# A change to a kernel

A Trainium2 kernel in raw Bass for eight cores. Each change is traced through the code before it is run; then its result is given, and at the end why.

## The inputs

From the reference program:

~~~python
kernel_name = 'mk_seq_postln_d1_jaxref_1024_6d45a6'
def setup_inputs(seed: int = 0):
    np.random.seed(seed)
    _w = jnp.asarray
    def _L0_attn_setup():
        import jax, jax.numpy as jnp
        import numpy as np
        B, S, D = (4, 2048, 1024)
        key = jax.random.key(seed)
        k1, k2 = jax.random.split(key)
        x = jax.random.normal(k1, (B, S, D), dtype=jnp.float32)
        W = jax.random.normal(k2, (2 * D, D), dtype=jnp.float32) * 0.02
        return {'x': x, 'W': W}
    _L0_attn_in = _L0_attn_setup()
    def _L0_ffn_setup():
        import jax, jax.numpy as jnp
        import numpy as np
        D_IN, D_HID = (1024, 4096)
        def _ternary(key, shape):
            return jax.random.randint(key, shape, -1, 2).astype(jnp.float32)
        def _tlin(x, w, s):
            return jnp.einsum('bsi,oi->bso', x, w) * s
        key = jax.random.key(seed)
        ks = jax.random.split(key, 12)
        inv = lambda fan: 1.0 / np.sqrt(fan).astype(np.float32)
        return {'x': jax.random.normal(ks[0], (4, 2048, D_IN), dtype=jnp.float32), 'w1_w': _ternary(ks[1], (D_HID, D_IN)), 'w1_s': jax.random.uniform(ks[2], (D_HID,), dtype=jnp.float32) * inv(D_IN), 'w2_w': _ternary(ks[3], (D_HID, D_IN)), 'w2_s': jax.random.uniform(ks[4], (D_HID,), dtype=jnp.float32) * inv(D_IN), 'h1_w': _ternary(ks[5], (D_HID, D_HID)), 'h1_s': jax.random.uniform(ks[6], (D_HID,), dtype=jnp.float32) * inv(D_HID), 'h2_w': _ternary(ks[7], (D_HID, D_HID)), 'h2_s': jax.random.uniform(ks[8], (D_HID,), dtype=jnp.float32) * inv(D_HID), 'w3_w': _ternary(ks[9], (D_IN, D_HID)), 'w3_s': jax.random.uniform(ks[10], (D_IN,), dtype=jnp.float32) * inv(D_HID)}
    _L0_ffn_in = _L0_ffn_setup()
    _d = {
        "L0_attn_x": _L0_attn_in["x"],
        "L0_attn_W": _L0_attn_in["W"],
        "L0_ffn_w1_w": _L0_ffn_in["w1_w"],
        "L0_ffn_w1_s": _L0_ffn_in["w1_s"],
        "L0_ffn_w2_w": _L0_ffn_in["w2_w"],
        "L0_ffn_w2_s": _L0_ffn_in["w2_s"],
        "L0_ffn_h1_w": _L0_ffn_in["h1_w"],
        "L0_ffn_h1_s": _L0_ffn_in["h1_s"],
        "L0_ffn_h2_w": _L0_ffn_in["h2_w"],
        "L0_ffn_h2_s": _L0_ffn_in["h2_s"],
        "L0_ffn_w3_w": _L0_ffn_in["w3_w"],
        "L0_ffn_w3_s": _L0_ffn_in["w3_s"],
    }
    _x0 = _d["L0_attn_x"]
    _d["L0_attn_x"] = jax.random.normal(jax.random.fold_in(jax.random.key(seed), 1), (2, 8192, 1024), dtype=_x0.dtype)
    del _x0
    return _d
~~~

## The kernel

This version passes the check below. Parts that the changes do not touch are left out, as marked.

~~~python
import ml_dtypes
import numpy as np
import concourse.bass as bass
import concourse.mybir as mybir
from concourse.bass_utils import run_bass_kernel_spmd
F32 = mybir.dt.float32
BF16 = mybir.dt.bfloat16
Act = mybir.ActivationFunctionType
Alu = mybir.AluOpType
AX = mybir.AxisListType
D = 1024
S = 8192
NSLOT = 16
NEG_BIG = -3.0e38
TAB_LNEXP = 6
TAB_SILU = 18
TAB_GELU = 10
KB1 = 1024
ITEMS = [[m for m in range(NSLOT) if m >= 2 * j] for j in range(8)]
PAIRS = [(j, m) for j, ms in enumerate(ITEMS) for m in ms]
NPAIR = len(PAIRS)
LAST_PAIR = [max(p for p in range(NPAIR) if PAIRS[p][0] == j) for j in range(8)]
FIRST = [j == 0 for j, m in PAIRS]
DIAG = [j == m // 2 for j, m in PAIRS]
HALVES = [1 if (DIAG[p] and PAIRS[p][1] % 2 == 0) else 2 for p in range(NPAIR)]
PREV = [max([q for q in range(p) if PAIRS[q][1] == PAIRS[p][1]], default=-1) for p in range(NPAIR)]
UPD = [sum(not f for f in FIRST[:p]) for p in range(NPAIR + 1)]
FIN = [sum(DIAG[:p]) for p in range(NPAIR + 1)]
FINAL_PAIR = [p for p in range(NPAIR) if DIAG[p]]
BLOCKS = [4 * h for h in HALVES]
BY_DMA = [n // 2 if p >= 4 and PAIRS[p][0] < 6 else 0 for p, n in enumerate(BLOCKS)]
NPB = 4
LAG = 3
PT_DMAS = [sum(BY_DMA[x] for x in range(p % NPB, p + 1, NPB)) for p in range(NPAIR)]
PIECES = ([("xq", 1, o, o + 2) for o in (0, 2, 4, 6)]
          + [("xq", q, o, o + 4) for q in (2, 3) for o in (0, 4)]
          + [(k, 2 * j + c, h) for j in range(8) for k in ("xt", "xk") for c in (0, 1) for h in (0, 1)]
          + [("wv", q) for q in range(4)])
NX = len(PIECES)
PIECES += [x for t in range(2) for x in (
    [("up", t, c) for c in range(32)]
    + [("h", t, g, i, q) for g in range(2) for i in range(16) for q in range(4)]
    + [("dn", t, oh, ch) for oh in range(2) for ch in range(8)])]
AT = {x: n for n, x in enumerate(PIECES)}
NLD = 8
NRAW = 3
KEPT = [x[0] == "dn" and x[2] == 1 and x[3] >= 4 for x in PIECES]
RING = [n for n in range(NX, len(PIECES)) if not KEPT[n]]
RING_AT = {n: k for k, n in enumerate(RING)}
DOWN_MM = 8 * 12 + 8
NEGM_C, ALPHA_C, RS_C = 0, NPAIR, 2 * NPAIR
NMT_C = 3 * NPAIR
L_C = NMT_C + 4
LINV_C = L_C + 16
BN_C = LINV_C + 16
MV_C = BN_C + 12 * 8
LNV_C = MV_C + 2 * 16
RSTD_C = LNV_C + 16
NB_C = RSTD_C + 16
EPS_C = NB_C + 16
ST_COLS = (EPS_C + 2 + 7) // 8 * 8
M5, M4, M3, M2, M1, M7, M6 = range(7)
W_FORM = [("add", 2), ("raw", 1), ("raw", 2), ("add", 0), ("add", 1), ("sub", 1), ("sub", 0)]
PLACE = [(0, 1, 2, 3), (0, 4, 5, 3)]
A12, A11, A22, A21 = range(4)
A_FORM = [("raw", A22), ("sub", 1), ("sub", 0), ("raw", A11), ("add", 1), ("add", 2), ("add", 0)]
PLAIN = (16, 48)
PLAIN_TILES = [((2, A12), (3, A22)), ((0, A11), (1, A21)), ((2, A11), (3, A21)), ((0, A12), (1, A22))]
def products(r):
    return 4 if r in PLAIN else 7
def forms_before(r):
    return r - sum(1 for x in PLAIN if x < r)
def piece_count(w):
    r, q = divmod(w, 4)
    return 4 * sum(products(x) for x in range(r)) + (q + 1) * products(r)
UP7 = tuple(range(3, 30, 2))
def seven_before(g):
    t, c = divmod(g, 32)
    return t * len(UP7) + sum(1 for x in UP7 if x < c)
def up_count(g):
    return 2 * g + 5 * seven_before(g)
def gates(g):
    return g + seven_before(g)
UP_BASE = [0]
for _c in range(31):
    UP_BASE.append(UP_BASE[-1] + (8 if _c in UP7 else 4))
UP_BEFORE = {}
_last = {}
for _c in range(32):
    for _j in range(7 if _c in UP7 else 4):
        UP_BEFORE[_c, _j] = _last.get((UP_BASE[_c] + _j) % 8)
    for _j in range(7 if _c in UP7 else 4):
        _last[(UP_BASE[_c] + _j) % 8] = (_c, _j)
SUB_AT = [max(2 * i + 1, 10 + i) if i < 15 else 31 for i in range(16)]
FORMS_AT = {61: 0, 62: 1, 64: 2, 65: 3}
SCL_O = 0
ST_O = 512
IDB_O = ST_O + 4 * ST_COLS
RQ_O = IDB_O + 256
A_O = RQ_O + 32 * KB1
B_O = A_O + 64 * KB1
C_O = B_O + 64 * KB1
W_O = C_O + 16 * KB1
SUM_O = W_O + 4 * KB1 * NRAW
TMP_O = SUM_O + 10 * KB1
END_O = TMP_O + 6 * KB1
class KB:
    def __init__(self):
        nc = bass.Bass("TRN2", target_bir_lowering=False)
        self.nc = nc
        def din(name, shape, dtype=F32):
            return nc.dram_tensor(name, shape, dtype, kind="ExternalInput").ap()
        self.d_xq = din("xqfm", [4, 2, 128, 4, 512])
        self.d_xt = din("xkt", [16, 2, 128, 4, 512])
        self.d_xk = din("xk", [16, 2, 128, 2, 1024])
        self.d_xqtok = din("xqtok", [NSLOT, 128, 1024])
        self.d_wk = din("wk", [4, 128, 2, 1024])
        self.d_wv = din("wv", [4, 128, 2, 1024])
        self.d_up = din("wblk", [32, 128, 4, 4, 128])
        self.d_h = (din("h1t", [16, 4, 128, 4, 4, 128]), din("h2t", [16, 4, 128, 4, 4, 128]))
        self.d_dn = din("w3t", [2, 8, 128, 4, 512])
        self.d_scl = din("scales", [128, 4, 32])
        self.d_s3 = din("s3bl", [128, 1024])
        self.d_id = din("identf", [128, 128])
        self.d_dm = din("dmaskin", [128, 512], BF16)
        self.outd = nc.dram_tensor("out", [NSLOT, 128, 1024], F32, kind="ExternalOutput").ap()
        self.d_x1r = nc.dram_tensor("x1rows", [128, NSLOT, 1024], BF16, kind="Internal").ap()
        self.ps = nc.alloc_psum_tensor("ps", [128, 4096], F32).ap()
        self.pst = []
        for b in range(4, 8):
            nc.psum_base = b
            self.pst.append(nc.alloc_psum_tensor(f"pst{b}", [128, 1024], BF16).ap())
        arena = nc.alloc_sbuf_tensor("arena", [128, END_O], mybir.dt.uint8)
        base = nc.lookup_mloc(arena).addr
        def at(name, off, shape, dtype):
            return nc.alloc_sbuf_tensor_at(name, shape, dtype, offset=base + off).ap()
# ... lines 137 to 160 left out
        self.z = at("z", RQ_O, [128, 8, 1024], F32)
        self.psb = [at(f"psb{i}", (C_O + 2 * i * KB1) if i < 3 else SUM_O, [128, 1024], BF16) for i in range(NPB)]
        self.ptb = [at(f"ptb{i}", (C_O + 6 * KB1 if i < 2 else SUM_O - 2 * KB1) + 2 * i * KB1, [128, 1024], BF16)
                    for i in range(NPB)]
        self.dm = at("dm", C_O + 10 * KB1, [128, 512], BF16)
        self.idf = at("idf", C_O + 11 * KB1, [128, 128], F32)
# ... lines 167 to 177 left out
        names = (
            "small eps first0 first1 first2 first3 first4 first5 first6 first7 first_v first_a cast_id ld0 ld1 ld2 ld3 ld4 ld5 ld6 ld7 q_mm q_ev_a q_ev_v "
            "s_mm t_mm o_mm rmax negm alpha expd pt_ev pt_dma0 pt_dma1 pt_dma2 pt_dma3 acc lsum linv norm "
            "xq_ld0 xq_ld1 f_t f_pt f_mm f_y f_bn f_mv f_lnv f_rstd f_nb f_x1 xt_mm xt_ev rows_st late x1_ld "
            "up_mm ucopied ucomb usum xform silu gate fadd0 fsub0 fadd1 fsub1 wsum h_mm copied comb gelu dn_mm z_mul z_add z_bn z_mv z_lnv z_rstd z_nb z_last z_out store").split()
        self.s = {n: nc.alloc_semaphore(name=n) for n in names}
    def load_table(self, e, idx):
        e.add_instruction(mybir.InstLoadActFuncSet(
            name=self.nc.get_next_instruction_name(), act_func_set_id=idx, ins=[], outs=[]))
    def col(self, c, n=1):
        return self.st[:, c:c + n]
# ... lines 189 to 203 left out
    def wait_cast(self, e, x):
        n = AT[x]
        e.wait_ge(self.s[f"ld{n % NLD}"], 16 * (n // NLD + 1))
    def weights(self, x):
        n = AT[x]
        return self.wl[x[3] - 4] if KEPT[n] else self.wb[RING_AT[n] % NRAW]
    def wait_weight_used(self, e, x):
        s = self.s
        if x[0] == "up":
            e.wait_ge(s["up_mm"], up_count(32 * x[1] + x[2] + 1))
        elif x[0] == "h":
            e.wait_ge(s["h_mm"], piece_count(128 * x[1] + 64 * x[2] + 4 * x[3] + x[4]))
        else:
            e.wait_ge(s["dn_mm"], DOWN_MM * x[1] + 8 * (8 * x[2] + x[3] + 1))
    def sync_program(self, e):
        s = self.s
        for o in range(8):
# ... lines 221 to 223 left out
            e.dma_start(out=self.wkf[o][:], in_=self.d_wk[o // 2][:, o % 2, :]).then_inc(s[f"first{o}"], 16)
        for p in range(NPAIR):
            if not BY_DMA[p]:
                continue
            e.wait_ge(s["expd"], p + 1)
            if p >= NPB:
                e.wait_ge(s["o_mm"], p - NPB + 1)
            for q in range(BLOCKS[p] - BY_DMA[p], BLOCKS[p]):
                e.dma_start(out=self.ptb[p % NPB][:, q * 128:(q + 1) * 128],
                            in_=self.psb[p % NPB][:, q * 128:(q + 1) * 128],
                            transpose=True).then_inc(s[f"pt_dma{p % NPB}"], 16)
        for m in range(NSLOT):
            e.wait_ge(s["f_x1"], m + 1)
# ... lines 237 to 249 left out
                if q < 7:
                    e.wait_ge(s["z_out"], 7 * t + q + 1)
                else:
                    e.wait_ge(s["z_last"], t + 1)
                e.dma_start(out=self.outd[8 * t + q], in_=self.z[:, q, :]).then_inc(s["store"], 16)
        e.wait_ge(s["store"], 16 * NSLOT)
    def gpsimd_program(self, e):
        s = self.s
        for n, x in enumerate(PIECES):
            src = self.piece(x)
            if n >= NLD:
                e.wait_ge(s[f"ld{n % NLD}"], 16 * (n // NLD))
            k = x[0]
            if k == "xq":
                dst = self.xqb[:, x[1], x[2]:x[3], :]
                if n == 0:
                    e.wait_ge(s["first5"], 32)
            elif k == "xt":
                dst = self.rxt[x[1] % 4][:, 4 * x[2]:4 * x[2] + 4, :]
                src = src.rearrange("p (a f) -> p a f", a=4)
                if x == ("xt", 1, 0):
                    e.wait_ge(s["first_v"], 16)
                    e.wait_ge(s["first_a"], 8)
                if x[1] >= 4:
                    e.wait_ge(s["s_mm"], LAST_PAIR[x[1] // 2 - 2] + 1)
            elif k == "xk":
                dst = self.rxk[x[1] % 4][:, 2 * x[2]:2 * x[2] + 2, :]
                src = src.rearrange("p (a f) -> p a f", a=2)
                if x[1] >= 4:
                    e.wait_ge(s["o_mm"], LAST_PAIR[x[1] // 2 - 2] + 1)
            elif k == "wv":
                e.wait_ge(s["norm"], 4)
                dst = self.wvb[:, 2 * x[1]:2 * x[1] + 2, :]
                src = src.rearrange("p (a f) -> p a f", a=2)
            else:
                dst = self.weights(x)[:]
                if KEPT[n]:
                    e.wait_ge(s["h_mm"], piece_count(128 * x[1] + 127))
                elif RING_AT[n] >= NRAW:
                    self.wait_weight_used(e, PIECES[RING[RING_AT[n] - NRAW]])
            e.dma_start(out=dst, in_=src).then_inc(s[f"ld{n % NLD}"], 16)
    def first_differences(self, e, t, i):
        s = self.s
        e.wait_ge(s["gate"], gates(32 * t + 2 * i + 2))
        if t == 0:
            e.wait_ge(s["rows_st"], 16 * NSLOT)
        else:
            e.wait_ge(s["store"], 16 * 8)
        e.tensor_sub(out=self.fsub[:, :, i, :], in0=self.hid[:, 0:2, i, :], in1=self.hid[:, 2:4, i, :]
                     ).then_inc(s["fsub0"], 1)
    def wait_second_forms(self, e, t, i):
        s = self.s
        e.wait_ge(s["h_mm"], piece_count(128 * t + 60 + i // 4))
        e.wait_ge(s["gelu"], 4 * (32 * t + i + 1))
    def second_differences(self, e, t, i):
        s = self.s
        place = PLACE[1]
        self.wait_second_forms(e, t, i)
        e.tensor_sub(out=self.fsub[:, 0, i, :], in0=self.hid[:, place[A12], i, :], in1=self.hid[:, place[A22], i, :]
                     ).then_inc(s["fsub1"], 1)
        e.tensor_sub(out=self.fsub[:, 1, i, :], in0=self.hid[:, place[A11], i, :], in1=self.hid[:, place[A21], i, :]
                     ).then_inc(s["fsub1"], 1)
    def scores(self, e, p):
        s, ps = self.s, self.ps
        j, m = PAIRS[p]
        b0 = 2 * (p % 2)
        if p == 0:
            e.wait_ge(s["q_ev_a"], 16)
            e.wait_ge(s["q_ev_v"], 16)
            e.wait_ge(s["cast_id"], 1)
        if p >= 2:
            e.wait_ge(s["expd"], p - 1)
        for h in range(HALVES[p]):
            self.wait_cast(e, ("xt", 2 * j + h, 1))
            masked = DIAG[p] and h == HALVES[p] - 1
            for dk in range(8):
                i = e.matmul(ps[:, (b0 + h) * 512:(b0 + h + 1) * 512], self.qp[:, m, dk, :],
                             self.rxt[(2 * j + h) % 4][:, dk, :], start=(dk == 0), stop=(dk == 7 and not masked))
            if masked:
                i = e.matmul(ps[:, (b0 + h) * 512:(b0 + h + 1) * 512], self.idb[:], self.dm[:],
                             start=False, stop=True)
        i.then_inc(s["s_mm"], 1)
    def transposes(self, e, p):
        s = self.s
        e.wait_ge(s["expd"], p + 1)
        if p >= 2:
            e.wait_ge(s["pt_ev"], p - 1)
        for q in range(BLOCKS[p] - BY_DMA[p]):
            i = e.transpose(self.pst[2 + p % 2][:, q * 128:(q + 1) * 128],
                            self.psb[p % NPB][:, q * 128:(q + 1) * 128], self.idb[:])
        i.then_inc(s["t_mm"], 1)
    def values(self, e, p):
        s, ps = self.s, self.ps
        j, m = PAIRS[p]
        e.wait_ge(s["pt_ev"], p + 1)
        if p >= 1:
            e.wait_ge(s["acc"], p)
        nk = 4 * HALVES[p]
        for h in range(HALVES[p]):
            self.wait_cast(e, ("xk", 2 * j + h, 1))
        for oh in range(2):
            for k in range(nk):
                if oh == 0 and k == nk - BY_DMA[p]:
                    e.wait_ge(s[f"pt_dma{p % NPB}"], 16 * PT_DMAS[p])
                i = e.matmul(ps[:, (4 + oh) * 512:(5 + oh) * 512], self.ptb[p % NPB][:, k * 128:(k + 1) * 128],
                             self.rxk[(2 * j + k // 4) % 4][:, k % 4, oh * 512:(oh + 1) * 512],
                             start=(k == 0), stop=(k == nk - 1))
        i.then_inc(s["o_mm"], 1)
    def x1_transposes(self, e, m):
        s = self.s
        e.wait_ge(s["f_x1"], m + 1)
        if m >= 2:
            e.wait_ge(s["xt_ev"], m - 1)
        for dd in range(8):
            i = e.transpose(self.pst[m % 2][:, dd * 128:(dd + 1) * 128],
                            self.x1[:, m, dd * 128:(dd + 1) * 128], self.idb[:])
        i.then_inc(s["xt_mm"], 1)
    def px_transposes(self, e, m):
        s = self.s
        e.wait_ge(s["norm"], m + 1)
        if m >= 2:
            e.wait_ge(s["f_pt"], m - 1)
        for dd in range(8):
            i = e.transpose(self.pst[2 + m % 2][:, dd * 128:(dd + 1) * 128],
                            self.px[:, m, dd * 128:(dd + 1) * 128], self.idb[:])
        i.then_inc(s["f_t"], 1)
    def tensor_program(self, e):
        s, ps = self.s, self.ps
        for qc in range(2):
            for o in range(8):
                if qc == 0:
                    e.wait_ge(s["first_v"], 2 * o + 2)
                    e.wait_ge(s["first_a"], o + 1)
                else:
                    self.wait_cast(e, ("xq", 1, o // 2 * 2, o // 2 * 2 + 2))
                for i in range(8):
                    if qc == 1 and o == 0:
                        e.wait_ge(s["q_ev_v" if i % 2 else "q_ev_a"], i // 2 + 1)
                    x = e.matmul(ps[:, i * 512:(i + 1) * 512], self.wkb[:, o, i * 128:(i + 1) * 128],
                                 self.xqb[:, qc, o, :], start=(o == 0), stop=(o == 7))
                    if o == 7:
                        x.then_inc(s["q_mm"], 1)
        for qc in range(2, 4):
            self.wait_cast(e, ("xq", qc, 0, 4))
            self.wait_cast(e, ("xq", qc, 4, 8))
            for i in range(8):
                e.wait_ge(s["q_ev_v" if i % 2 else "q_ev_a"], 4 * (qc - 1) + i // 2 + 1)
                for o in range(8):
                    x = e.matmul(ps[:, i * 512:(i + 1) * 512], self.wkb[:, o, i * 128:(i + 1) * 128],
                                 self.xqb[:, qc, o, :], start=(o == 0), stop=(o == 7))
                x.then_inc(s["q_mm"], 1)
        for k in range(NPAIR + LAG):
            if k < NPAIR:
                self.scores(e, k)
            if 1 <= k <= NPAIR:
                self.transposes(e, k - 1)
            if k == NPAIR + LAG - 1:
                e.wait_ge(s["pt_ev"], NPAIR - 1)
                self.px_transposes(e, 0)
            if k >= LAG:
                self.values(e, k - LAG)
        e.wait_ge(s["pt_ev"], NPAIR)
        for m in range(NSLOT):
            if m + 1 < NSLOT:
                self.px_transposes(e, m + 1)
            e.wait_ge(s["f_pt"], m + 1)
            if m == 0:
                self.wait_cast(e, ("wv", 3))
                e.wait_ge(s["expd"], NPAIR)
            if m >= 2:
                e.wait_ge(s["f_y"], m - 1)
            for oh in range(2):
                b = 2 * (m % 2) + oh
                for dd in range(8):
                    i = e.matmul(ps[:, b * 512:(b + 1) * 512], self.pxt[m % 2][:, dd, :],
                                 self.wvb[:, dd, oh * 512:(oh + 1) * 512], start=(dd == 0), stop=(dd == 7))
            i.then_inc(s["f_mm"], 1)
            if 4 <= m < 12:
                if m == 4:
                    e.wait_ge(s["acc"], NPAIR)
                self.x1_transposes(e, m - 4)
        for t in range(2):
            for c in range(32):
                g = 32 * t + c
                self.wait_cast(e, ("up", t, c))
                if c == 0 and t == 0:
                    e.wait_ge(s["xt_ev"], 8)
                    e.wait_ge(s["f_y"], NSLOT)
                elif c == 0:
                    e.wait_ge(s["x1_ld"], 16 * 64)
                    e.wait_ge(s["z_mul"], 12)
                elif c == 1 and t == 0:
                    e.wait_ge(s["f_pt"], 16)
                elif c == 1:
                    e.wait_ge(s["z_mul"], 16)
                self.up_products(e, t, c)
            for g in range(2):
                for i in range(16):
                    for q in range(4):
                        self.seven_products(e, t, g, i, q)
            for oh in range(2):
                for ch in range(8 if oh == 0 else 4):
                    self.wait_cast(e, ("dn", t, oh, ch))
                    if oh == 0:
                        e.wait_ge(s["gelu"], 4 * (32 * t + 16 + 2 * ch + 2))
                    for tc in range(8):
                        if ch == 0 and oh == 0:
                            self.wait_bank(e, 7 * 32 * (t + 1) + tc)
                        elif ch == 0:
                            e.wait_ge(s["z_mul"], 16 * t + tc + 1)
                        self.last_products(e, t, oh, ch, tc).then_inc(s["dn_mm"], 1)
            for tc in range(8):
                for ch in range(4, 8):
                    if tc == 0:
                        self.wait_cast(e, ("dn", t, 1, ch))
                    x = self.last_products(e, t, 1, ch, tc)
                x.then_inc(s["dn_mm"], 1)
    def last_products(self, e, t, oh, ch, tc):
        wt = self.weights(("dn", t, oh, ch)).rearrange("p (a f) -> p a f", a=4)
        for dl in range(4):
            h = self.hid[:, 2 * (dl % 2) + tc // 4, 2 * ch + dl // 2, :]
            x = e.matmul(self.ps[:, tc * 512:(tc + 1) * 512], h[:, (tc % 4) * 128:(tc % 4 + 1) * 128], wt[:, dl, :],
                         start=(ch == 0 and dl == 0), stop=(ch == 7 and dl == 3))
        return x
    def up_bank(self, c, j):
        b = (UP_BASE[c] + j) % 8
        return self.ps[:, b * 512:(b + 1) * 512]
    def wait_up_bank(self, e, t, c, j):
        s = self.s
        before = UP_BEFORE[c, j]
        if before is None:
            return
        x, i = before
        g = 32 * t + x
        f = seven_before(g)
        if x not in UP7:
            e.wait_ge(s["silu" if i < 2 else "gate"], gates(g) + 1)
            return
        if i in (M5, M4, M3):
            e.wait_ge(s["ucopied"], 3 * f + i + 1)
        if i in (M3, M2, M1, M7, M6):
            e.wait_ge(s["ucomb"], 8 * f + {M3: 2, M2: 6, M1: 7, M7: 5, M6: 8}[i])
    def up_products(self, e, t, c):
        s = self.s
        raw = self.weights(("up", t, c)).rearrange("p (b k f) -> p b k f", b=4, k=4)
        if c not in UP7:
            for w in range(2):
                for dd in range(8):
                    for th in range(2):
                        if dd == 0:
                            self.wait_up_bank(e, t, c, 2 * w + th)
                        i = e.matmul(self.up_bank(c, 2 * w + th), raw[:, (2, 0)[w] + dd % 2, dd // 2, :],
                                     self.x1fm[:, dd, th * 512:(th + 1) * 512], start=(dd == 0), stop=(dd == 7))
                i.then_inc(s["up_mm"], 1)
            return
        e.wait_ge(s["usum"], 2 * seven_before(32 * t + c) + 2)
        e.wait_ge(s["xform"], 8 * (t + 1))
        for j in range(7):
            self.wait_up_bank(e, t, c, j)
            wk, wi = W_FORM[j]
            wf = {"raw": raw, "add": self.wadd[0], "sub": self.wsub[0]}[wk]
            ak, ai = A_FORM[j]
            for k in range(4):
                if ak == "raw":
                    x = self.x1fm[:, 2 * k + (ai in (A21, A22)), (ai in (A11, A21)) * 512:(ai in (A11, A21)) * 512 + 512]
# ... lines 515 to 539 left out
    def seven_products(self, e, t, g, i, q):
        s, ps = self.s, self.ps
        hp = 128 * t + 64 * g + 4 * i + q
        raw = self.weights(("h", t, g, i, q)).rearrange("p (b k f) -> p b k f", b=4, k=4)
# ... lines 544 to 558 left out
        for j in range(7):
# ... lines 560 to 571 left out
            for k in range(4):
                x = e.matmul(ps[:, (n % 8) * 512:(n % 8 + 1) * 512], wf[:, wi, k, :], af[:, ai, 4 * q + k, :],
                             start=(q == 0 and k == 0), stop=(q == 3 and k == 3))
            x.then_inc(s["h_mm"], 1)
    def plain_products(self, e, r, q, raw, place):
        s = self.s
        for j in range(4):
            if q == 0:
                self.wait_bank(e, 7 * r + j)
            for b, (wi, ai) in enumerate(PLAIN_TILES[j]):
                for k in range(4):
                    x = e.matmul(self.bank(r, j), raw[:, wi, k, :], self.hid[:, place[ai], 4 * q + k, :],
                                 start=(q == 0 and k == 0 and b == 0), stop=(q == 3 and k == 3 and b == 1))
            x.then_inc(s["h_mm"], 1)
    def bank(self, r, j):
        b = (7 * r + j) % 8
        return self.ps[:, b * 512:(b + 1) * 512]
    def wait_product(self, e, r, j):
        e.wait_ge(self.s["h_mm"], piece_count(4 * r + 3) - products(r) + j + 1)
    def scale_result(self, e, t, oh, tc):
        s = self.s
        zz = self.z[:, tc, oh * 512:(oh + 1) * 512]
        e.wait_ge(s["dn_mm"], DOWN_MM * t + (56 if oh == 0 else 96) + tc + 1)
        e.tensor_mul(out=zz, in0=self.ps[:, tc * 512:(tc + 1) * 512],
                     in1=self.s3[:, oh * 512:(oh + 1) * 512]).then_inc(s["z_mul"], 1)
    def sum_result(self, e, t, oh, tc):
        s = self.s
        k = 16 * t + 8 * oh + tc
        zz = self.z[:, tc, oh * 512:(oh + 1) * 512]
        e.wait_ge(s["z_mul"], k + 1)
        e.tensor_add(out=zz, in0=zz, in1=self.x1r[:, tc, oh * 512:(oh + 1) * 512]).then_inc(s["z_add"], 1)
        e.wait_ge(s["z_add"], k + 1)
        e.bn_stats(out=self.col(BN_C + 12 * tc + 6 * oh, 6), in_=zz).then_inc(s["z_bn"], 1)
    def weight_sums(self, e, t, hp):
        s = self.s
        g, i, q = hp // 64, hp // 4 % 16, hp % 4
        raw = self.weights(("h", t, g, i, q)).rearrange("p (b k f) -> p b k f", b=4, k=4)
        self.wait_cast(e, ("h", t, g, i, q))
        if hp >= 2:
            before = hp - 2
            while (32 * t + before // 4) in PLAIN:
                before -= 2
            e.wait_ge(s["h_mm"], piece_count(128 * t + before))
        e.tensor_add(out=self.wadd[hp % 2][:], in0=raw[:, 0:3], in1=raw[:, 1:4]).then_inc(s["wsum"], 1)
        e.tensor_sub(out=self.wsub[hp % 2][:], in0=raw[:, 0:2], in1=raw[:, 2:4]).then_inc(s["wsum"], 1)
    def up_sums(self, e, t, c):
        s = self.s
        raw = self.weights(("up", t, c)).rearrange("p (b k f) -> p b k f", b=4, k=4)
        self.wait_cast(e, ("up", t, c))
        if c - 2 in UP7:
            e.wait_ge(s["up_mm"], up_count(32 * t + c - 1))
        e.tensor_add(out=self.wadd[0][:], in0=raw[:, 0:3], in1=raw[:, 1:4]).then_inc(s["usum"], 1)
        e.tensor_sub(out=self.wsub[0][:], in0=raw[:, 0:2], in1=raw[:, 2:4]).then_inc(s["usum"], 1)
# ... lines 625 to 642 left out
    def wait_up(self, e, g, j):
        e.wait_ge(self.s["up_mm"], up_count(g) + j + 1)
# ... lines 645 to 653 left out
        e.wait_ge(s["ucomb"], 8 * f + 1)
        e.tensor_add(out=ta[:], in0=self.up_bank(c, M3), in1=ta[:]).then_inc(s["ucomb"], 1)
        self.wait_up(e, g, M2)
        e.tensor_sub(out=tb[:], in0=self.up_bank(c, M2), in1=tb[:]).then_inc(s["ucomb"], 1)
        self.wait_up(e, g, M1)
        e.tensor_sub(out=tc[:], in0=self.up_bank(c, M1), in1=tc[:]).then_inc(s["ucomb"], 1)
        self.wait_up(e, g, M7)
        e.wait_ge(s["ucomb"], 8 * f + 4)
        e.tensor_sub(out=tc[:], in0=tc[:], in1=self.up_bank(c, M7)).then_inc(s["ucomb"], 1)
        e.wait_ge(s["ucopied"], 3 * f + 3)
        e.tensor_sub(out=td[:], in0=td[:], in1=self.up_bank(c, M2)).then_inc(s["ucomb"], 1)
        e.wait_ge(s["ucomb"], 8 * f + 6)
        e.tensor_add(out=td[:], in0=td[:], in1=self.up_bank(c, M1)).then_inc(s["ucomb"], 1)
        self.wait_up(e, g, M6)
        e.wait_ge(s["ucomb"], 8 * f + 7)
        e.tensor_add(out=td[:], in0=td[:], in1=self.up_bank(c, M6)).then_inc(s["ucomb"], 1)
        s2 = self.scl[:, 1, c:c + 1]
        e.wait_ge(s["silu"], gates(g) + 2)
        e.scalar_tensor_tensor(out=self.hid[:, 2 * (c % 2) + 1, c // 2, :], in0=tb[:], scalar=s2, in1=tc[:],
                               op0=Alu.mult, op1=Alu.mult).then_inc(s["gate"], 1)
        e.wait_ge(s["ucomb"], 8 * f + 8)
        e.scalar_tensor_tensor(out=self.hid[:, 2 * (c % 2), c // 2, :], in0=td[:], scalar=s2, in1=ta[:],
                               op0=Alu.mult, op1=Alu.mult).then_inc(s["gate"], 1)
    def combine(self, e, t, r):
        s = self.s
        a, b, c = self.tmp
        f = forms_before(r)
        e.wait_ge(s["copied"], 3 * f + 2)
        if r >= 1:
            e.wait_ge(s["gelu"], 4 * r - 1)
        e.tensor_add(out=c[:], in0=b[:], in1=a[:]).then_inc(s["comb"], 1)
        self.wait_product(e, r, M3)
        e.wait_ge(s["comb"], 8 * f + 1)
        e.tensor_add(out=a[:], in0=self.bank(r, M3), in1=a[:]).then_inc(s["comb"], 1)
        self.wait_product(e, r, M2)
        e.tensor_sub(out=b[:], in0=self.bank(r, M2), in1=b[:]).then_inc(s["comb"], 1)
        self.wait_product(e, r, M1)
        e.wait_ge(s["comb"], 8 * f + 1)
        e.tensor_sub(out=c[:], in0=self.bank(r, M1), in1=c[:]).then_inc(s["comb"], 1)
        self.wait_product(e, r, M7)
        e.wait_ge(s["comb"], 8 * f + 4)
        e.tensor_sub(out=c[:], in0=c[:], in1=self.bank(r, M7)).then_inc(s["comb"], 1)
        e.wait_ge(s["copied"], 3 * f + 3)
        e.tensor_sub(out=a[:], in0=a[:], in1=self.bank(r, M2)).then_inc(s["comb"], 1)
        e.wait_ge(s["comb"], 8 * f + 6)
        e.tensor_add(out=a[:], in0=a[:], in1=self.bank(r, M1)).then_inc(s["comb"], 1)
        self.wait_product(e, r, M6)
        e.wait_ge(s["comb"], 8 * f + 7)
        e.tensor_add(out=a[:], in0=a[:], in1=self.bank(r, M6)).then_inc(s["comb"], 1)
    def first_sums(self, e, t, i):
        s = self.s
        e.wait_ge(s["gate"], gates(32 * t + 2 * i + 2))
        e.tensor_add(out=self.fadd[:, :, i, :], in0=self.hid[:, 0:3, i, :], in1=self.hid[:, 1:4, i, :]
                     ).then_inc(s["fadd0"], 1)
    def second_sums(self, e, t, i):
        s = self.s
        self.wait_second_forms(e, t, i)
        for k, (u, v) in enumerate(((A12, A11), (A11, A22), (A22, A21))):
            e.tensor_add(out=self.fadd[:, k, i, :], in0=self.hid[:, PLACE[1][u], i, :],
                         in1=self.hid[:, PLACE[1][v], i, :]).then_inc(s["fadd1"], 1)
    def vector_program(self, e):
        s, ps = self.s, self.ps
        e.memset(self.eps4, 2.5e-6).then_inc(s["eps"], 1)
        e.memset(self.eps1, 1.0e-5).then_inc(s["eps"], 1)
        for o in range(8):
            e.wait_ge(s[f"first{o}"], 32)
            e.tensor_copy(out=self.xqb[:, 0, o, :], in_=self.xqf[o][:]).then_inc(s["first_v"], 1)
            e.tensor_copy(out=self.wkb[:, o, 0:512], in_=self.wkf[o][:, 0:512]).then_inc(s["first_v"], 1)
        for qc in range(4):
            if qc == 2:
                e.wait_ge(s["small"], 16 * 3)
                e.tensor_copy(out=self.idb[:], in_=self.idf[:]).then_inc(s["cast_id"], 1)
            for i in (1, 3, 5, 7):
                e.wait_ge(s["q_mm"], qc * 8 + i + 1)
                e.tensor_copy(out=self.qp[:, 4 * qc:4 * qc + 4, i, :],
                              in_=ps[:, i * 512:(i + 1) * 512].rearrange("p (a f) -> p a f", a=4)
                              ).then_inc(s["q_ev_v"], 1)
        for k in range(NPAIR + LAG):
            if k < NPAIR:
                j, m = PAIRS[k]
                w = 512 * HALVES[k]
                b0 = 2 * (k % 2)
                src = ps[:, b0 * 512:b0 * 512 + w]
                e.wait_ge(s["s_mm"], k + 1)
                if FIRST[k]:
                    e.reduce_max(out=self.col(NEGM_C + k), in_=src, axis=AX.X, negate=True).then_inc(s["negm"], 1)
                else:
                    nmt = self.col(NMT_C + k % 4)
                    e.reduce_max(out=nmt, in_=src, axis=AX.X, negate=True).then_inc(s["rmax"], 1)
                    e.wait_ge(s["rmax"], UPD[k] + 1)
                    e.tensor_scalar(out=self.col(NEGM_C + k), in0=nmt, scalar1=self.col(NEGM_C + PREV[k]),
                                    scalar2=None, op0=Alu.min).then_inc(s["negm"], 1)
            if k >= LAG:
                p = k - LAG
                j, m = PAIRS[p]
                src = ps[:, 4 * 512:6 * 512]
                e.wait_ge(s["o_mm"], p + 1)
                e.wait_ge(s["expd"], p + 1)
                if FIRST[p]:
                    e.tensor_copy(out=self.oacc[:, m, :], in_=src).then_inc(s["acc"], 1)
                else:
                    al = self.col(ALPHA_C + p)
                    e.wait_ge(s["acc"], PREV[p] + 1)
                    e.scalar_tensor_tensor(out=self.oacc[:, m, :], in0=self.oacc[:, m, :], scalar=al, in1=src,
                                           op0=Alu.mult, op1=Alu.add).then_inc(s["acc"], 1)
                    lp = self.col(L_C + m) if not FIRST[PREV[p]] else self.col(RS_C + PREV[p])
                    if UPD[p] >= 1:
                        e.wait_ge(s["lsum"], UPD[p])
                    e.scalar_tensor_tensor(out=self.col(L_C + m), in0=lp, scalar=al, in1=self.col(RS_C + p),
                                           op0=Alu.mult, op1=Alu.add).then_inc(s["lsum"], 1)
                if DIAG[p]:
                    lf = self.col(L_C + m) if not FIRST[p] else self.col(RS_C + p)
                    if not FIRST[p]:
                        e.wait_ge(s["lsum"], UPD[p + 1])
                    e.reciprocal(out=self.col(LINV_C + m), in_=lf).then_inc(s["linv"], 1)
        for m in range(NSLOT + 1):
            if m < NSLOT:
                b = 2 * (m % 2)
                y = self.y[m % 3]
                e.wait_ge(s["f_mm"], m + 1)
                e.wait_ge(s[f"xq_ld{m % 2}"], 16 * (m // 2 + 1))
                if m >= 3:
                    e.wait_ge(s["f_x1"], m - 2)
                e.scalar_tensor_tensor(out=y[:], in0=ps[:, b * 512:(b + 2) * 512], scalar=0.5, in1=self.xqt[m % 2][:],
                                       op0=Alu.mult, op1=Alu.add).then_inc(s["f_y"], 1)
                bn = BN_C + 12 * (m % 2)
                e.wait_ge(s["f_y"], m + 1)
                e.bn_stats(out=self.col(bn, 6), in_=y[:, 0:512]).then_inc(s["f_bn"], 1)
                e.bn_stats(out=self.col(bn + 6, 6), in_=y[:, 512:1024]).then_inc(s["f_bn"], 1)
                e.wait_ge(s["f_bn"], 2 * m + 2)
                e.bn_aggr(out=self.col(MV_C + 2 * m, 2), in_=self.col(bn, 12)).then_inc(s["f_mv"], 1)
            if m >= 1:
                q = m - 1
                e.wait_ge(s["f_rstd"], q + 1)
                e.scalar_tensor_tensor(out=self.col(NB_C + q), in0=self.col(MV_C + 2 * q), scalar=-1.0,
                                       in1=self.col(RSTD_C + q), op0=Alu.mult, op1=Alu.mult).then_inc(s["f_nb"], 1)
        for t in range(2):
            for c in range(32):
                g = 32 * t + c
                if c == 31:
                    e.wait_ge(s["up_mm"], up_count(32 * t + max(UP7) + 1))
                    self.weight_sums(e, t, 0)
                if c == 0 and t == 0:
                    e.wait_ge(s["f_x1"], NSLOT)
                    e.wait_ge(s["f_pt"], NSLOT)
                elif c == 0:
                    e.wait_ge(s["dn_mm"], DOWN_MM)
                if c in UP7:
                    self.up_combine(e, t, c)
                else:
                    e.wait_ge(s["silu"], gates(g) + 1)
                    e.wait_ge(s["up_mm"], up_count(g) + 2)
                    b = (UP_BASE[c] + 2) % 8
                    e.scalar_tensor_tensor(out=self.hid[:, 2 * (c % 2):2 * (c % 2) + 2, c // 2, :],
                                           in0=ps[:, b * 512:(b + 2) * 512].rearrange("p (h f) -> p h f", h=2),
                                           scalar=self.scl[:, 1, c:c + 1],
                                           in1=self.s1t.rearrange("p (h f) -> p h f", h=2),
                                           op0=Alu.mult, op1=Alu.mult).then_inc(s["gate"], 1)
                if c == 0:
                    self.x1_forms(e, t)
                    self.up_sums(e, t, min(UP7))
                if c in UP7 and c + 2 in UP7:
                    self.up_sums(e, t, c + 2)
                if c % 2 == 1:
                    self.first_sums(e, t, c // 2)
                for i in range(16):
                    if SUB_AT[i] == c:
                        self.first_differences(e, t, i)
            for hp in range(128):
                r = 32 * t + hp // 4
                if hp == 0:
                    e.wait_ge(s["gate"], gates(32 * (t + 1)))
                if hp + 1 < 128 and 32 * t + (hp + 1) // 4 not in PLAIN:
                    self.weight_sums(e, t, hp + 1)
                if hp % 4 == 3 and r not in PLAIN:
                    self.combine(e, t, r)
                if hp in FORMS_AT:
                    for i in range(4 * FORMS_AT[hp], 4 * FORMS_AT[hp] + 4):
                        self.second_sums(e, t, i)
                        self.second_differences(e, t, i)
            e.wait_ge(s["late"], 16 * (2 + 2 * t))
            for tc in range(8):
                self.scale_result(e, t, 0, tc)
            for tc in range(8):
                self.sum_result(e, t, 0, tc)
            for tc in range(8):
                self.scale_result(e, t, 1, tc)
                self.sum_result(e, t, 1, tc)
                e.wait_ge(s["z_bn"], 16 * t + 8 + tc + 1)
                e.bn_aggr(out=self.col(MV_C + 2 * tc, 2), in_=self.col(BN_C + 12 * tc, 12)).then_inc(s["z_mv"], 1)
                if tc >= 1:
# ... lines 845 to 852 left out
    def normalise(self, e, m):
        s = self.s
        p = FINAL_PAIR[m]
        e.wait_ge(s["linv"], m + 1)
        e.wait_ge(s["acc"], p + 1)
        e.wait_ge(s["s_mm"], p + 1)
        e.activation(out=self.px[:, m, :], in_=self.oacc[:, m, :], func=Act.Copy,
                     scale=self.col(LINV_C + m)).then_inc(s["norm"], 1)
    def px_copy(self, e, q):
        s = self.s
        e.wait_ge(s["norm"], 10)
        e.wait_ge(s["f_t"], q + 1)
        if q >= 2:
            e.wait_ge(s["f_mm"], q - 1)
        e.copy(out=self.pxt[q % 2].rearrange("p a f -> p (a f)"), in_=self.pst[2 + q % 2][:]).then_inc(s["f_pt"], 1)
    def load_rows(self, e, m):
        s = self.s
        if m < 2:
            e.wait_ge(s["norm"], 9 + m)
        else:
            e.wait_ge(s["f_y"], m - 1)
        e.dma_start(out=self.xqt[m % 2][:], in_=self.d_xqtok[m]).then_inc(s[f"xq_ld{m % 2}"], 16)
    def rstd_of_rows(self, e, m):
        s = self.s
        e.wait_ge(s["f_mv"], m + 1)
        e.activation(out=self.col(LNV_C + m), in_=self.col(MV_C + 2 * m + 1), func=Act.Ln,
                     bias=self.eps4).then_inc(s["f_lnv"], 1)
        e.wait_ge(s["f_lnv"], m + 1)
        e.activation(out=self.col(RSTD_C + m), in_=self.col(LNV_C + m), func=Act.Exp,
                     scale=-0.5).then_inc(s["f_rstd"], 1)
    def scalar_program(self, e):
        s, ps = self.s, self.ps
        self.load_table(e, TAB_LNEXP)
        for o in range(8):
# ... lines 887 to 891 left out
        for qc in range(4):
            for i in (0, 2, 4, 6):
                e.wait_ge(s["q_mm"], qc * 8 + i + 1)
                e.copy(out=self.qp[:, 4 * qc:4 * qc + 4, i, :],
                       in_=ps[:, i * 512:(i + 1) * 512].rearrange("p (a f) -> p a f", a=4)).then_inc(s["q_ev_a"], 1)
        for k in range(NPAIR + LAG + 1):
            if 1 <= k <= NPAIR:
                p = k - 1
                w = 128 * (BLOCKS[p] - BY_DMA[p])
                e.wait_ge(s["t_mm"], p + 1)
                if p >= NPB:
                    e.wait_ge(s["o_mm"], p - NPB + 1)
                e.copy(out=self.ptb[p % NPB][:, 0:w], in_=self.pst[2 + p % 2][:, 0:w]).then_inc(s["pt_ev"], 1)
            if k < NPAIR:
                w = 512 * HALVES[k]
                b0 = 2 * (k % 2)
                e.wait_ge(s["negm"], k + 1)
                if not FIRST[k]:
                    e.activation(out=self.col(ALPHA_C + k), in_=self.col(NEGM_C + PREV[k]), func=Act.Exp,
                                 scale=-1.0, bias=self.col(NEGM_C + k)).then_inc(s["alpha"], 1)
                if k >= NPB:
                    e.wait_ge(s["t_mm"], k - NPB + 1)
                    if BY_DMA[k - NPB]:
                        e.wait_ge(s[f"pt_dma{k % NPB}"], 16 * PT_DMAS[k - NPB])
                e.activation(out=self.psb[k % NPB][:, 0:w], in_=ps[:, b0 * 512:b0 * 512 + w], func=Act.Exp,
                             bias=self.col(NEGM_C + k), accum_out=self.col(RS_C + k)).then_inc(s["expd"], 1)
            if k == NPAIR + LAG - 2:
                self.load_rows(e, 0)
                self.load_rows(e, 1)
            if k == NPAIR + LAG - 1:
                self.px_copy(e, 0)
            if k > LAG and DIAG[k - LAG - 1]:
# ... lines 924 to 970 left out
        def gelu(tile, block, after):
            if after:
                e.wait_ge(s["comb"], 8 * f + after)
            row = 2 * i + (1 if block in (A21, A22) else 0)
            e.activation(out=self.hid[:, place[block], i, :], in_=tile, func=Act.Gelu,
                         scale=self.scl[:, 2 + g, row:row + 1]).then_inc(s["gelu"], 1)
# ... lines 977 to 997 left out
    def silu(self, e, t, c):
        s, ps = self.s, self.ps
        g = 32 * t + c
        s1 = self.scl[:, 0, c:c + 1]
        if g >= 1:
            e.wait_ge(s["gate"], gates(g))
        if c not in UP7:
            b = UP_BASE[c] % 8
            e.wait_ge(s["up_mm"], up_count(g) + 1)
            e.activation(out=self.s1t[:], in_=ps[:, b * 512:(b + 2) * 512], func=Act.Silu, scale=s1
                         ).then_inc(s["silu"], 1)
            return
# ... lines 1010 to 1020 left out
    def x1_copy(self, e, m):
        s = self.s
        e.wait_ge(s["xt_mm"], m + 1)
        e.copy(out=self.x1fm[:, :, m * 128:(m + 1) * 128],
               in_=self.pst[m % 2].rearrange("p (a f) -> p a f", a=8)).then_inc(s["xt_ev"], 1)
# ... lines 1026 to 1028 left out
            def _(e):
                self.sync_program(e)
            @block.gpsimd
            def _(e):
                self.gpsimd_program(e)
            @block.tensor
            def _(e):
                self.tensor_program(e)
            @block.vector
            def _(e):
                self.vector_program(e)
            @block.scalar
            def _(e):
                self.scalar_program(e)
        return self.nc
def _rows(c):
    return ((4 * np.arange(16) + c)[:, None] * 128 + np.arange(128)[None, :]).reshape(-1)
def _stage_inputs(inp):
    f32 = np.float32
    def arr(name):
        return np.ascontiguousarray(np.asarray(inp[name]), dtype=f32)
    def lay(a, shape, perm):
        return np.ascontiguousarray(a.reshape(shape).transpose(perm))
    x = arr("L0_attn_x")
    W = arr("L0_attn_W")
# ... lines 1054 to 1074 left out
    for core in range(8):
# ... lines 1076 to 1085 left out
_NC_CACHE = {}
def _get_nc():
    if "nc" not in _NC_CACHE:
        _NC_CACHE["nc"] = KB().build()
    return _NC_CACHE["nc"]
def kernel(**inputs):
    nc = _get_nc()
    in_maps = _stage_inputs(inputs)
    res = run_bass_kernel_spmd(nc, in_maps, core_ids=list(range(8)))
    out = np.zeros((2, S, D), dtype=np.float32)
    for core in range(8):
        b, c = divmod(core, 4)
        out[b, _rows(c)] = res.results[core]["out"].reshape(2048, 1024)
    return out
~~~

## The check

Each version is built for the chip and then run in the instruction-level simulator with its race detector on. The run must end, and the outputs must be finite and agree with the reference within bounds. A version can fail by a data race, a semaphore race, a deadlock, NaN or inf, wrong values, a read of memory that it has not written, or a refusal by the build. The simulator fills memory that was never written with NaN and refuses most reads of bytes that still belong to an earlier tile.

## Change 1, to the kernel above

~~~diff
--- before.py
+++ after.py
@@ -31,6 +31,7 @@
 BY_DMA = [n // 2 if p >= 4 and PAIRS[p][0] < 6 else 0 for p, n in enumerate(BLOCKS)]
 NPB = 4
 LAG = 3
+O_BANK = [{NPAIR - 3: 0, NPAIR - 2: 2}.get(p, 4) for p in range(NPAIR)]
 PT_DMAS = [sum(BY_DMA[x] for x in range(p % NPB, p + 1, NPB)) for p in range(NPAIR)]
 PIECES = ([("xq", 1, o, o + 2) for o in (0, 2, 4, 6)]
           + [("xq", q, o, o + 4) for q in (2, 3) for o in (0, 4)]
@@ -342,8 +343,13 @@
         s, ps = self.s, self.ps
         j, m = PAIRS[p]
         e.wait_ge(s["pt_ev"], p + 1)
-        if p >= 1:
-            e.wait_ge(s["acc"], p)
+        if O_BANK[p] == 4:
+            before = max([x for x in range(p) if O_BANK[x] == 4], default=-1)
+            if before >= 0:
+                e.wait_ge(s["acc"], before + 1)
+        else:
+            e.wait_ge(s["expd"], p + 2)
+            e.wait_ge(s["negm"], p + 2)
         nk = 4 * HALVES[p]
         for h in range(HALVES[p]):
             self.wait_cast(e, ("xk", 2 * j + h, 1))
@@ -351,7 +357,7 @@
             for k in range(nk):
                 if oh == 0 and k == nk - BY_DMA[p]:
                     e.wait_ge(s[f"pt_dma{p % NPB}"], 16 * PT_DMAS[p])
-                i = e.matmul(ps[:, (4 + oh) * 512:(5 + oh) * 512], self.ptb[p % NPB][:, k * 128:(k + 1) * 128],
+                i = e.matmul(ps[:, (O_BANK[p] + oh) * 512:(O_BANK[p] + oh + 1) * 512], self.ptb[p % NPB][:, k * 128:(k + 1) * 128],
                              self.rxk[(2 * j + k // 4) % 4][:, k % 4, oh * 512:(oh + 1) * 512],
                              start=(k == 0), stop=(k == nk - 1))
         i.then_inc(s["o_mm"], 1)
@@ -746,7 +752,7 @@
             if k >= LAG:
                 p = k - LAG
                 j, m = PAIRS[p]
-                src = ps[:, 4 * 512:6 * 512]
+                src = ps[:, O_BANK[p] * 512:(O_BANK[p] + 2) * 512]
                 e.wait_ge(s["o_mm"], p + 1)
                 e.wait_ge(s["expd"], p + 1)
                 if FIRST[p]:
~~~

### Trace

1. The hunks, in order.
 - Hunk 1 adds `O_BANK`, a list over pairs holding a first PSUM bank: 0 for `NPAIR - 3`, 2 for `NPAIR - 2`, 4 elsewhere.
 - Hunk 2 (`values`) replaces the wait `acc >= p` with `acc >= before + 1` for bank-4 pairs, and with `expd >= p + 2` and `negm >= p + 2` for the two others.
 - Hunk 3 (`values`) moves the matmul output to banks `O_BANK[p]` and `O_BANK[p] + 1`.
 - Hunk 4 (`vector_program`) moves the `src` of the accumulation to the same two banks.

2. Numbers. The item counts are 16, 14, 12, 10, 8, 6, 4, 2, so `NPAIR` is 72. Pairs 66..69 are (6,12)..(6,15); 70 is (7,14) and 71 is (7,15). So `O_BANK[69] = 0`, `O_BANK[70] = 2`, and 71 keeps 4. `DIAG` holds for 66, 67, 70 and 71, and not for 68 or 69. `HALVES[70]` is 1 and `HALVES[71]` is 2. `BY_DMA` is 0 for all pairs with j of 6 or 7. `O_BANK` reads `NPAIR`, which is defined above it.

3. Ordinary trips. For p = 0, `before` is -1 and there is no wait, as the old `p >= 1` test gave. For p = 40, `before` is 39 and the wait is `acc >= 40`, the old value. For p = 71, `before` is 68 and the wait is `acc >= 69`. Banks 4 and 5 were last written by pair 68, whose reader raises `acc` to 69, so that wait covers the reuse.

4. Does `values(69)` overwrite scores still being read in banks 0 and 1? `scores` uses `b0 = 2 * (p % 2)`: pair 70 wrote bank 0 and pair 68 wrote banks 0 and 1. The waits are `expd >= 71` and `negm >= 71`. The 71st `expd` is the exp of pair 70, and the 71st `negm` follows the `reduce_max` of pair 70. Both readers have finished, and `scores(71)` writes banks 2 and 3 only. Closed by the two new waits.

5. Does `values(70)` do so in banks 2 and 3? Scores of pair 71 are there. `expd >= 72` and `negm >= 72` mean that the exp and the maximum of pair 71 are done. No later `scores` exists. This is also ordered.

6. Can the new waits hang? TensorE runs `values(69)` at k = 72, after `transposes(71)`, which already waits `expd >= 72`. The exp of pair 71 needs `negm >= 72`, which VectorE raises at k = 71 before it handles pair 68. VectorE's earlier step, pair 67 at k = 70, needs `o_mm >= 68`, issued by TensorE at k = 70. ScalarE's exp 71 needs `t_mm >= 68`, raised earlier still. No cycle appears among the printed waits. `acc` still rises in program order on VectorE, so the `PREV[p] + 1` waits keep their meaning.

7. The reader. VectorE at k = 72 waits `o_mm >= 70` and reads banks 0 and 1; at k = 73 it reads banks 2 and 3 after `o_mm >= 71`; at k = 74 banks 4 and 5 after `o_mm >= 72`. The index agrees with the writer on each. The operand is one PSUM tensor of 1024 fp32 columns across two banks, as before, with the other tensor `oacc` in SBUF, so its form has not changed.

8. Who next writes banks 0..3 after these reads? The projection loop in `tensor_program` has `b = 2 * (m % 2) + oh`. Row tile m = 0 writes banks 0 and 1; m = 1 writes banks 2 and 3. Before the change only score readers used these banks, and `e.wait_ge(s["expd"], NPAIR)` at m = 0 covered the exp (with the maxima behind it). Now VectorE's accumulation of pair 69 also reads banks 0 and 1, and finishes with `acc = 70`. Does anything make TensorE wait for that?

9. Direct TensorE waits from that point to the first m = 0 matmul:
 - `values(70)`: `pt_ev >= 71`, `expd >= 72`, `negm >= 72`, and the cast of xk.
 - k = 74: `pt_ev >= 71`, then `px_transposes(0)`: `norm >= 1`.
 - `values(71)`: `pt_ev >= 72`, `acc >= 69`, and the casts of xk.
 - `pt_ev >= 72`; `px_transposes(1)`: `norm >= 2`.
 - `f_pt >= 1`, the `("wv", 3)` load, `expd >= 72`.
 
 The largest `acc` value is 69, which is pair 68. The `negm` of pair 71 precedes pair 69's accumulation on VectorE. The `acc >= NPAIR` wait stands only at m = 4, after the matmuls of that m.

10. Indirect route through `f_pt >= 1`. `px_copy(0)` waits `norm >= 10` and `f_t >= 1`. `norm` 10 is `normalise(9)`, whose pair (4,9) is 53, so `acc >= 54`. ScalarE program order may bring more. `px_copy(0)` sits at k = 74. The printed condition `DIAG[k - LAG - 1]` is true at k = 71 for pair 67, so m = 13 with `acc >= 68`; at k = 72 and 73 it tests pairs 68 and 69, both false. At k = 74 it tests pair 70, which would wait `acc >= 71`, but that `if` is placed after `px_copy(0)` in the iteration. The body is left out, yet its position is printed. Other ScalarE waits there are `t_mm >= 72`, `o_mm >= 68` and the `norm` waits in `load_rows`. None reaches `acc` 70.

11. Route through wv. The gpsimd load waits `norm >= 4` and earlier loads' counts; the preceding xt and xk loads for j = 7 wait on `s_mm` and `o_mm` of `LAST_PAIR[5]`. These also lie before pair 69. So no path joins the read of pair 69 to the m = 0 write.

12. Is m = 1 exposed too? It needs `f_pt >= 2`. `px_copy(1)` is in left-out scalar lines; if it follows k = 74's normalise, `acc >= 71` orders banks 2 and 3. That one is not needed for the finding.

13. Does time hide it? Between `o_mm` 70 and the m = 0 write TensorE runs 8 matmuls for pair 70, 8 transposes, 16 matmuls for pair 71 and 8 more transposes. VectorE would often be done by then, but that gap is not an order: the Trainium skill says that engines run independently and meet only through semaphores, and that a TensorE write with a VectorE read on one bank and quadrant is a PSUM collision. A detector that follows orderings has a TensorE write and a VectorE read of banks 0 and 1 with none between them.

14. Weighing. The moved outputs are correctly guarded against the score readers, and no hang shows. The uncovered side is the following phase: the projection of m = 0 overwrites banks 0 and 1 with no wait for `acc >= 70`. The pair's read is unordered on every schedule, although the timing may be harmless. The forecast is a data race on PSUM between VectorE's accumulation of pair 69 and the first projection matmul; the remaining chance is that a left-out line supplies an order or that the detector judges by time.

Verdict before the run: it fails with a data race (chance of passing: 10 in 100).

### Result

The version failed with a data race.

~~~text
PsumBankConflict: PSUM bank conflict (core 0): PE WRITE(ps) and the earlier DVE READ(ps) both use PSUM bank 0, partitions 0-31, and nothing orders them: the earlier instruction is DVE instruction #300 and engine PE is only synchronized with DVE instructions through #298.
Prior Instruction I-18426 : DVE TensorScalarPtr out=[dt.float32@oacc_67_set+15360:[[16384, 128], [1, 1024]]] in=[dt.float32@oacc_67_set+15360:[[16384, 128], [1, 1024]], dt.float32@stats_44_set+141:[[432, 128], [1, 1]], dt.float32@ps_set:[[4096, 128], [1, 1024]]] op0=AluOpType.mult reverse0=False op1=AluOpType.add reverse1=False apply_transpose=False is_tensor_scalar_addr=False is_scalar_tensor_tensor=True is_tensor_tensor_scan=False negate_second_output=False  update:S[acc]++1
Current Instruction I-5423 :  PE Matmult out=[dt.float32@ps_set:[[4096, 128], [1, 512]]] in=[dt.bfloat16@wvb_68_set:[[8192, 128], [1, 512]], dt.bfloat16@pxt0_74_set:[[1024, 128], [1, 128]]] start_tensor_calc=True stop_tensor_calc=False tile_size=(128, 128) tile_position=(0, 0) 
~~~

## Trying a fix

Steps 8 to 11 found this fault. DVE #300 is the accumulation of pair 69: `stats` column 141 is `ALPHA_C + 69`, `oacc` offset 15360 is m = 15. The PE matmul on `pxt0` is projection m = 0. PE's #298 fits `acc >= 69`. The repair tried here is `acc >= 70` there and, for banks 2 and 3, `acc >= 71` at m = 1.

~~~diff
--- before.py
+++ after.py
@@ -423,5 +423,7 @@
                 self.wait_cast(e, ("wv", 3))
                 e.wait_ge(s["expd"], NPAIR)
-            if m >= 2:
+            if m < 2:
+                e.wait_ge(s["acc"], NPAIR - 2 + m)
+            else:
                 e.wait_ge(s["f_y"], m - 1)
             for oh in range(2):
~~~

`acc` reaches 70 and 71 after the reads of banks 0, 1 and of 2, 3, so both first projections follow their readers. Those accumulations need only `o_mm >= 70` and `o_mm >= 71`, issued earlier by TensorE, so no cycle appears. `acc` rises on VectorE alone, in program order. Later row tiles keep `f_y`, and m = 4 keeps `acc >= NPAIR`. The remaining risk is a left-out line that leaned on the removed `acc >= p` waits. Chance of passing: 90 in 100.

The patched version passed the check.

The run confirms that the two waits order the first projections after pairs 69 and 70; the patched version was not run on a chip. It cures the fault and keeps the moved banks. The m = 1 wait was not tested alone, and an order through left-out lines may already exist. The forecast's "need only `o_mm >= 70` and `o_mm >= 71`" is false: `e.wait_ge(s["expd"], p + 1)`, `acc` at `PREV[p] + 1` and `lsum` are awaited too.

## Why change 1 failed

Accesses of one PSUM bank and quadrant by two engines need an order, as the message says of bank 0, partitions 0-31. Before the change the accumulation read banks 4 and 5, and `expd >= NPAIR` covered the score readers of banks 0 to 3. A chip has no order for the moved read either: the Trainium skill's PSUM page says that a TensorE write meeting a VectorE read in one bank and quadrant raises an error and spoils the read. Whether they meet was not run.

The trace in hindsight. Steps 8 and 9 decided it. Recounted, the 72 pairs, `O_BANK[69] = 0`, `before` = 68 and the listed waits hold. Step 6 holds as well: no hang appeared in the patched version.

Steps 10 and 12 rested on left-out scalar lines. The failing run settles step 10's doubt: no unseen line orders pair 69's read before the m = 0 write. Step 12's doubt about m = 1 stays open, since the patched version waits for 71 there and the failing run ended at m = 0.

To carry over. When a result moves to other PSUM banks, find the next writer of those banks, in a later phase too, and check that it is ordered after the new reader, by a direct wait or through a chain of waits; an order after the old readers alone is not enough.
